# A change to a kernel

A Trainium2 kernel in Tile for eight cores. Each change is traced through the code before it is run; then its result is given, and at the end why.

## The inputs

From the reference program:

~~~python
kernel_name = 'mk_sandwich_d1_jaxref_r8_130b8c'
~~~

The reference program's inputs, by name, type and shape, before any split over the cores:

~~~text
L0_attn_x: bfloat16 [16, 512, 128]
L0_attn_Wq: bfloat16 [128, 128]
L0_attn_bq: bfloat16 [128]
L0_attn_Wk: bfloat16 [128, 128]
L0_attn_bk: bfloat16 [128]
L0_attn_Wv: bfloat16 [128, 128]
L0_attn_bv: bfloat16 [128]
L0_attn_Wp: bfloat16 [128, 128]
L0_attn_bp: bfloat16 [128]
L0_ffn_gate_w: bfloat16 [128, 16]
L0_ffn_gate_b: bfloat16 [16]
L0_ffn_w1: bfloat16 [16, 128, 176]
L0_ffn_b1: bfloat16 [16, 176]
L0_ffn_w3: bfloat16 [16, 128, 176]
L0_ffn_b3: bfloat16 [16, 176]
L0_ffn_w2: bfloat16 [16, 176, 128]
L0_ffn_b2: bfloat16 [16, 128]
L0_ffn_sw1: bfloat16 [128, 352]
L0_ffn_sb1: bfloat16 [352]
L0_ffn_sw3: bfloat16 [128, 352]
L0_ffn_sb3: bfloat16 [352]
L0_ffn_sw2: bfloat16 [352, 128]
L0_ffn_sb2: bfloat16 [128]
~~~

## The kernel

This version passes the check below. Lines that stand in the diff are not repeated here, as marked.

~~~python
import functools
import math
import numpy as np
import concourse.bass as bass
from concourse import mybir
from concourse.kernels.custom_comms.operand import get_peer_info
from concourse.libnrt import ArmIdentity
dt = mybir.dt
AF = mybir.ActivationFunctionType
ALU = mybir.AluOpType
PSUM = bass.MemoryType.PSUM
BF, F32, F16 = dt.bfloat16, dt.float32, dt.float16
NTOK, C, NH, HS = 1024, 128, 16, 8
B, T, NT, HT = 2, 512, 4, 256
E, INTER, NCH = 16, 176, 22
# ... lines 16 to 21 stand in the diff
    p = np.arange(128)
    t = np.arange(T, dtype=np.float64)
    inv = 1.0 / 10000.0 ** (np.arange(HS // 2) * 2.0 / HS)
    ang = t[None, :] * inv[(p % HS) // 2][:, None]
    kmask = ((p[:, None] // HS) % 4 == np.arange(4)[None, :]).astype(np.float64)
    sel = np.zeros((128, 128))
    for e in range(E):
        sel[e, 8 * e : 8 * e + 8] = 1.0
    iota = np.tile(np.arange(E, dtype=np.float64), (128, 1))
    hind = (p[:, None] // HS == np.arange(NH)[None, :]).astype(np.float64)
    parts = [np.cos(ang), np.sin(ang), np.eye(128), sel, kmask, iota, hind]
    return np.concatenate(parts, axis=1).astype(np.float16)
def kernel(tc, ins, outs):
    nc = tc.nc
    out = outs[0][:, :, :].rearrange("b t c -> (b t) c")
    I = {k[3:]: v for k, v in ins.items()}
    V, G, S, PE, SY = nc.vector, nc.gpsimd, nc.scalar, nc.tensor, nc.sync
    with (
        tc.tile_pool(name="const", bufs=1) as cp,
        tc.tile_pool(name="act", bufs=2) as ap,
        tc.tile_pool(name="small", bufs=4) as sp,
        tc.tile_pool(name="work", bufs=3) as wp,
        tc.tile_pool(name="silu", bufs=12) as slp,
        tc.tile_pool(name="exact", bufs=1) as xp,
        tc.tile_pool(name="keep", bufs=4) as xp2,
        tc.tile_pool(name="probs", bufs=8) as ptp,
        tc.tile_pool(name="psS", bufs=2, space=PSUM) as psS,
        tc.tile_pool(name="psA", bufs=1, space=PSUM) as psA,
# ... lines 50 to 56 stand in the diff
        xs = cp.tile([128, B * NT, C], BF, name="xs")
        xin = I["attn_x"][:, :, :].rearrange("b (t p) c -> p (b t) c", p=128)
        SY.dma_start(xs[:, 0:NT, :], xin[:, 0:NT, :])
        tab = const_table()
        ctab = nc.inline_tensor(tab, "ctab")
        cst = cp.tile([128, tab.shape[1]], F16, name="cst")
        wsb = cp.tile([128, 4, C], BF, name="wsb")
        brow = cp.tile([1, 4, C], BF, name="brow")
        wn = ("attn_Wq", "attn_Wk", "attn_Wv", "attn_Wp")
        bn = ("attn_bq", "attn_bk", "attn_bv", "attn_bp")
# ... lines 67 to 81 stand in the diff
        gw = cp.tile([128, E], BF, name="gw")
        SY.dma_start(gw[:], I["ffn_gate_w"][:, :])
        gb = cp.tile([1, E], BF, name="gb")
        SY.dma_start(gb[:], I["ffn_gate_b"][None, :])
        NW = E * INTER
        wraw = [cp.tile([128, SHP + NW], BF, name=f"wraw{i}") for i in range(2)]
        braw = [cp.tile([1, SHP + NW], BF, name=f"braw{i}") for i in range(2)]
# ... lines 89 to 96 stand in the diff
            SY.dma_start(braw[i][:, SHP:], I["ffn_b" + n][:, :].rearrange("e h -> (e h)")[None, :])
            SY.dma_start(wraw[i][:, SHP:].rearrange("d (e h) -> d e h", e=E), I["ffn_w" + n][:, :, :].rearrange("e d h -> d e h"))
        SY.dma_start(sw2[:, 0:2, :], I["ffn_sw2"][0:256, :].rearrange("(c p) d -> p c d", p=128))
        SY.dma_start(sw2[0:96, 2, :], I["ffn_sw2"][256:352, :])
        SY.dma_start(w2s[:], I["ffn_w2"][:, :, :].rearrange("e (r c) d -> (e r) c d", c=NCH))
        b2a = cp.tile([E + 1, C], BF, name="b2a")
        SY.dma_start(b2a[0:E, :], I["ffn_b2"][:, :])
        SY.dma_start(b2a[E : E + 1, :], I["ffn_sb2"][None, :])
        ones = cp.tile([1, T], BF, name="ones")
# ... lines 106 to 113 stand in the diff
        for i in (1, 0):
            for dst, src in ((brot[:, i, :], brow[:, i, :]), (wrot[:, i, :], wsb[:, i, :])):
                d2 = dst.rearrange("p (h two) -> p h two", two=2)
                s2 = src.rearrange("p (h two) -> p h two", two=2)
# ... lines 118 to 155 stand in the diff
        def ln_stats(srcs):
            n = len(srcs)
            st = sp.tile([128, NT, 6], F32, name="st")
            mv = sp.tile([128, NT, 2], F32, name="mv")
            for t, s in enumerate(srcs):
                V.bn_stats(st[:, t, :], s)
                V.bn_aggr(mv[:, t, :], st[:, t, :])
            ve = sp.tile([128, NT], F32, name="ve")
            V.tensor_scalar_add(ve[:, 0:n], mv[:, 0:n, 1], EPS)
            rs = sp.tile([128, NT], F32, name="rs")
            G.tensor_tensor(rs[:, 0:n], ve[:, 0:n], mhalf[:, 0:n], op=ALU.pow)
            return mv, rs
        def normalize(eng, dst, src, mv, rs, t):
            eng.tensor_scalar(dst, src, mv[:, t, 0:1], rs[:, t : t + 1], op0=ALU.subtract, op1=ALU.mult)
        def transposes(srcs):
            pt = psH.tile([128, T], F16, name="h")
            for t, s in enumerate(srcs):
                PE.transpose(pt[:, 128 * t : 128 * t + 128], s, ident)
# ... lines 174 to 228 stand in the diff
            pr = sp.tile([128, 1], F32, name="pr")
            V.tensor_tensor(pr[:], mqk[:, 0:1], mqk[:, 1:2], op=ALU.mult)
            pbd = psH.tile([1, NH], F32, name="h")
            PE.matmul(pbd[:], pr[:], hind32[:], start=True, stop=True)
            bd = sp.tile([1, 1], F32, name="bd")
            V.reduce_max(bd[:], pbd[:], axis=mybir.AxisListType.X)
# ... lines 235 to 242 stand in the diff
        def attend(p):
            b, half = p
            qr, kz, _ = QK[b]
            q0 = HT * half
            av = psA.tile([128, 2, HT], F32, name="av")
            yT = ap.tile([128, HT], F16, name="yT")
            Y[p] = yT
            started = set()
            units = [(kb, ip) for kb in range(2 * half + 1) for ip in range(2)] + [(2 * half + 1, None)]
            for jp in range(2):
                js = (2 * jp, 2 * jp + 1)
                for u, (kb, ip) in enumerate(units):
                    pt = ptp.tile([128, 2, T], BF, name="pt")
                    su = psS.tile([128, 2, T], F32, name="su")
                    iis = (2 * ip, 2 * ip + 1) if ip is not None else range(4)
                    n = T // len(iis)
                    for x, i in enumerate(iis):
                        for jj, j in enumerate(js):
                            PE.matmul(
                                su[:, jj, n * x : n * x + n],
                                kz[32 * j : 32 * j + 32, i, 128 * kb : 128 * kb + 128],
                                qr[32 * j : 32 * j + 32, q0 + HT - n : q0 + HT],
                                start=True,
                                stop=True,
                            )
                    S.activation(pt[:], su[:], AF.Exp, scale=1.0 / math.sqrt(HS))
                    if kb >= 2 * half:
                        m = 2 * len(iis)
                        v = pt[:].rearrange("p j (i q) -> p (j i) q", q=n)[:, :, 0:128]
                        G.affine_select(v, v, pattern=[[0, m], [1, 128]], compare_op=ALU.is_ge, fill=0.0, base=0, channel_multiplier=-1)
                    def values(js=js, pt=pt, kb=kb, iis=iis, n=n, last=(jp == 1 and u == len(units) - 1)):
                        for x, i in enumerate(iis):
                            for k in range(2):
                                for jj, j in enumerate(js):
                                    PE.matmul(
                                        av[32 * j : 32 * j + 32, k, HT - n : HT],
                                        onez[:, i, :] if k else vz[b][:, kb, 4 * j + i, :],
                                        pt[:, jj, n * x : n * x + n],
                                        start=j not in started,
                                        stop=True,
                                        tile_position=(0, 32 * j),
                                        skip_group_check=True,
                                    )
                                    started.add(j)
                        if last:
# ... lines 288 to 295 stand in the diff
            b, half = p
            qr, kr, yT = QK[b][0], QK[b][2], Y[p]
            dq, dk, dv = (dp.tile([C, T], F16, name=f"x{n}{b}{half}") for n in "qkv")
            with tc.If(GUARD[b] == 0):
                SY.dma_start(dq[:], qr[:])
                SY.dma_start(dk[:], kr[:])
                yat = xp.tile([128, 2, C], F16, name="xy")
                for h in range(NH):
                    hs = slice(HS * h, HS * h + HS)
                    for t in range(NT):
                        SY.dma_start(dv[hs, 128 * t : 128 * t + 128].rearrange("d p -> p d"), vz[b][:, t, h, HS * (h % 4) : HS * (h % 4) + HS])
                for h in range(NH):
                    hs = slice(HS * h, HS * h + HS)
                    qt = xp.tile([128, 2, HS], F16, name="xqt")
                    for t in range(2):
                        tt = 2 * half + t
                        SY.dma_start(qt[:, t, :], dq[hs, 128 * tt : 128 * tt + 128].rearrange("d p -> p d"))
                    kb = xp.tile([128, HS, T], F16, name="xkb")
                    SY.dma_start(kb[:], dk[hs, :].unsqueeze(0).to_broadcast([128, HS, T]))
                    vb = xp.tile([128, HS, T], F16, name="xvb")
                    SY.dma_start(vb[:], dv[hs, :].unsqueeze(0).to_broadcast([128, HS, T]))
                    b3 = [128, HS, T]
                    for t in range(2):
                        big = xp.tile(b3, F32, name="xbig")
                        G.tensor_tensor(big[:], kb[:], qt[:, t, :].unsqueeze(2).to_broadcast(b3), op=ALU.mult)
                        sc = xp.tile([128, T], F32, name="xsc")
                        V.reduce_sum(sc[:], big[:].rearrange("p d k -> p k d"), axis=mybir.AxisListType.X)
                        G.affine_select(
                            sc[:],
                            sc[:],
                            pattern=[[-1, T]],
                            compare_op=ALU.is_ge,
                            fill=-1e10,
                            base=HT * half + 128 * t,
                            channel_multiplier=1,
                        )
                        mx = xp.tile([128, 1], F32, name="xmx")
                        V.reduce_max(mx[:], sc[:], axis=mybir.AxisListType.X)
                        V.tensor_scalar(sc[:], sc[:], mx[:], None, op0=ALU.subtract)
                        pe = xp.tile([128, T], F32, name="xpe")
                        G.tensor_tensor(pe[:], base[:, 0:1].to_broadcast([128, T]), sc[:], op=ALU.pow)
                        V.reduce_sum(mx[:], pe[:], axis=mybir.AxisListType.X)
                        V.reciprocal(mx[:], mx[:])
                        big = xp.tile(b3, F32, name="xbig")
                        G.tensor_tensor(big[:], vb[:], pe[:].unsqueeze(1).to_broadcast(b3), op=ALU.mult)
                        o1 = xp.tile([128, HS], F32, name="xo")
                        V.reduce_sum(o1[:], big[:], axis=mybir.AxisListType.X)
                        G.tensor_scalar_mul(yat[:, t, hs], o1[:], mx[:])
                dy = dp.tile([128, 2, C], F16, name=f"xy{b}{half}")
                SY.dma_start(dy[:], yat[:])
# ... lines 346 to 390 stand in the diff
            oh = sp.tile(bc, F32, name="oh")
            oh2 = sp.tile(bc, F32, name="oh2")
# ... lines 393 to 405 stand in the diff
            ex = sp.tile(bc, F32, name="ex")
            V.scalar_tensor_tensor(ex[:], th[:], 1.0, dn[:], op0=ALU.add, op1=ALU.mult)
            sm = sp.tile([128, 2], F32, name="sm")
            V.reduce_sum(sm[:], ex[:], axis=mybir.AxisListType.X)
            V.reciprocal(sm[:], sm[:])
            V.tensor_tensor(oh[:], oh[:], ex[:], op=ALU.mult)
# ... lines 412 to 437 stand in the diff
            groups.append([(w1v[:, :, c], w3v[:, :, c], w2s[:, c, :]) for c in range(c0, min(c0 + 4, NCH))])
        NG = len(groups)
        def up(p, g):
            f = F[p]
            su = psS.tile([128, 4, HT], F32, name="su")
            n = len(groups[g])
            for k, (wa, _, _) in enumerate(groups[g]):
                PE.matmul(su[:, k, :], wa, f["xs1"][:], start=True, stop=True, skip_group_check=True)
# ... lines 446 to 492 stand in the diff
            SY.dma_start(out[row : row + HT, :].rearrange("(p t) c -> p t c", t=2), yfin[p][:])
            for arm in tc.SwitchCoreId([mybir.EngineType.Pool, mybir.EngineType.SP]):
                r = arm.logical % 8
                if r != 0:
                    peer = to_rank0(arm.node_id_4, arm.logical)
                    cc.remote_dma(
                        recv[p][r, :, :].rearrange("(p t) c -> p t c", t=2),
                        yfin[p][:],
                        remote_sem=sem,
                        pid=peer.peer_pid,
                        routing_id=peer.peer_routing_id,
                        dma_engine_mask=peer.peer_dma_mask,
                    )
                else:
                    cc.wait_entry_barrier(synchronizes=[recv[p][:]])
                    n_in = sum(to_rank0(arm.node_id_4, arm.logical + q).peer_dma_mask.bit_count() for q in range(1, 8))
                    cc.wait_inc(sem, n_in, acquire=[recv[p][:]])
                    SY.dma_start(
# ... lines 511 to 586 stand in the diff
    return {a.logical: a.pa for a in arms}
@functools.cache
def to_rank0(node, logical):
    m = logical_map(node)
    return get_peer_info(m[logical], m[logical - logical % 8])
~~~

## The check

Each version is built for the chip and then run in the instruction-level simulator with its race detector on. The run must end, and the outputs must be finite and agree with the reference within bounds. A version can fail by a data race, a semaphore race, a deadlock, NaN or inf, wrong values, a read of memory that it has not written, or a refusal by the build. The simulator fills memory that was never written with NaN and refuses most reads of bytes that still belong to an earlier tile. Tile gives a tile its slot at its first write; tiles of one tag take their slots in the order in which the code first writes them, while other ready work may be reordered; a deadlock over slots is found when the kernel is built.

## Change 1, to the kernel above

~~~diff
--- before.py
+++ after.py
@@ -16,6 +16,7 @@
 SH, SHP = 352, 384
 EPS = 1e-5
 LIMIT = 75.0
+WARM, DELAY = 24, 3
 def input_shard_spec():
     return {"L0_attn_x": (("core_a", "core_b", "hbm"), None, None)}
 def const_table():
@@ -50,7 +51,9 @@
         tc.tile_pool(name="psH", bufs=2, space=PSUM) as psH,
         tc.tile_pool(name="psY", bufs=1, space=PSUM) as psY,
         tc.tile_pool(name="dram", bufs=1, space=bass.MemoryType.DRAM) as dp,
-        tc.manual_schedule(engines={mybir.EngineType.Activation}),
+        tc.manual_schedule(
+            engines={mybir.EngineType.Activation, mybir.EngineType.PE, mybir.EngineType.DVE, mybir.EngineType.Pool}
+        ),
     ):
         zero = cp.tile([128, T], BF, name="zero")
         V.memset(zero[:], 0.0)
@@ -67,15 +70,16 @@
         for i in (0, 1):
             S.dma_start(brow[:, i, :], I[bn[i]][None, :])
         S.dma_start(cst[:], ctab[:, :])
-        for i in range(4):
+        for i in (1, 0, 2):
             SY.dma_start(wsb[:, i, :], I[wn[i]][:, :])
+        SY.dma_start(xs[:, NT:, :], xin[:, NT:, :])
+        SY.dma_start(wsb[:, 3, :], I[wn[3]][:, :])
         for i in (2, 3):
             SY.dma_start(brow[:, i, :], I[bn[i]][None, :])
         o = 2 * T
         cosT, sinT = cst[:, 0:T], cst[:, T:o]
         ident, self_, kmask, iota = cst[:, o : o + 128], cst[0 : E + 1, o + 128 : o + 256], cst[:, o + 256 : o + 260], cst[:, o + 260 : o + 276]
         hind = cst[:, o + 276 : o + 292]
-        SY.dma_start(xs[:, NT:, :], xin[:, NT:, :])
         xr = cp.tile([128, B, 2, 2, C], BF, name="xr")
         for b in range(B):
             SY.dma_start(xr[:, b, :, :, :], I["attn_x"][b, :, :].rearrange("(f p t) c -> p f t c", f=2, t=2))
@@ -89,8 +93,6 @@
         w2s = cp.tile([128, NCH, C], BF, name="w2s")
         sw2 = cp.tile([128, 3, C], BF, name="sw2")
         for i in range(2):
-            G.memset(wraw[i][:, SH:SHP], 0.0)
-            G.memset(braw[i][:, SH:SHP], 0.0)
             n = "13"[i]
             SY.dma_start(wraw[i][:, 0:SH], I["ffn_sw" + n][:, :])
             SY.dma_start(braw[i][:, 0:SH], I["ffn_sb" + n][None, :])
@@ -106,8 +108,12 @@
         V.memset(ones[:], 1.0)
         mhalf = cp.tile([128, NT], F32, name="mhalf")
         V.memset(mhalf[:], -0.5)
-        warm = psY.tile([128, T], F32, name="y")
-        for _ in range(10):
+        vz = [cp.tile([128, NT, NH, 32], F16, name=f"vz{b}") for b in range(B)]
+        for v in vz:
+            V.memset(v[:], 0.0)
+        kzs = [cp.tile([128, 4, T], F16, name=f"kz{b}") for b in range(B)]
+        warm = psH.tile([128, T], F32, name="h")
+        for _ in range(WARM):
             PE.matmul(warm[:], zero[:, 0:128], zero[:], start=True, stop=True)
         wrot = cp.tile([128, 2, C], BF, name="wrot")
         brot = cp.tile([1, 2, C], BF, name="brot")
@@ -118,38 +124,29 @@
                 S.activation(d2[:, :, 0], s2[:, :, 1], AF.Copy, scale=-1.0)
                 S.activation(d2[:, :, 1], s2[:, :, 0], AF.Copy)
         bcp = psA.tile([128, 4], F32, name="av")
-        for i in range(2):
+        for i in (1, 0):
             PE.matmul(bcp[:, 2 * i : 2 * i + 1], brow[:, i, :], ones[:, 0:1], start=True, stop=True, skip_group_check=True)
             PE.matmul(bcp[:, 2 * i + 1 : 2 * i + 2], brot[:, i, :], ones[:, 0:1], start=True, stop=True, skip_group_check=True)
         bcol = cp.tile([128, 4], F32, name="bcol")
-        V.tensor_copy(bcol[:], bcp[:])
         base = cp.tile([128, 2], F32, name="base")
-        G.memset(base[:], math.exp(1.0 / math.sqrt(HS)))
         nmean = cp.tile([128, 128], BF, name="nmean")
-        G.memset(nmean[:], -1.0 / C)
         inv1 = cp.tile([1, 128], BF, name="inv1")
-        G.memset(inv1[:], 1.0 / C)
+        hind32 = cp.tile([128, NH], F32, name="hind32")
+        onez = cp.tile([128, 4, 32], F16, name="onez")
         wfold = [cp.tile([128, SHP + NW], F16, name=f"wfold{i}") for i in range(2)]
         wpc = cp.tile([128, C], F16, name="wpc")
         bpc = cp.tile([1, C], F16, name="bpc")
-        for dst, src, n in ((wpc, wsb, 128), (bpc, brow, 1)):
-            wm = cp.tile([n, 1], F32, name=f"wm{n}")
-            V.reduce_sum(wm[:], src[:, 3, :], axis=mybir.AxisListType.X)
-            V.tensor_scalar_mul(wm[:], wm[:], 1.0 / C)
-            V.tensor_scalar(dst[:], src[:, 3, :], wm[:], None, op0=ALU.subtract)
-        hind32 = cp.tile([128, NH], F32, name="hind32")
-        G.tensor_copy(hind32[:], hind)
-        vz = []
-        kzs = []
-        for b in range(B):
-            v = cp.tile([128, NT, NH, 32], F16, name=f"vz{b}")
-            V.memset(v[:], 0.0)
-            vz.append(v)
-            kzs.append(cp.tile([128, 4, T], F16, name=f"kz{b}"))
-        onez = cp.tile([128, 4, 32], F16, name="onez")
-        G.memset(onez[:], 0.0)
-        for i in range(4):
-            G.memset(onez[:, i, HS * i : HS * i + HS], 1.0)
+        def pool_constants():
+            G.memset(onez[:], 0.0)
+            for i in range(4):
+                G.memset(onez[:, i, HS * i : HS * i + HS], 1.0)
+            G.memset(base[:], math.exp(1.0 / math.sqrt(HS)))
+            G.memset(nmean[:], -1.0 / C)
+            G.memset(inv1[:], 1.0 / C)
+            for i in range(2):
+                G.memset(wraw[i][:, SH:SHP], 0.0)
+                G.memset(braw[i][:, SH:SHP], 0.0)
+            G.tensor_copy(hind32[:], hind)
         PIECES = ((0, 0), (1, 0), (0, 1), (1, 1))
         yfin = {p: cp.tile([128, 2, C], BF, name=f"yfin{p[0]}{p[1]}") for p in PIECES}
         recv = {p: dp.tile([8, HT, C], BF, name=f"recv{p[0]}{p[1]}") for p in PIECES}
@@ -174,55 +171,83 @@
             return pt[:, 0 : 128 * len(srcs)]
         X2, QK, GUARD, Y, F = {}, {}, {}, {}, {}
         GENG = (mybir.EngineType.SP, mybir.EngineType.DVE, mybir.EngineType.Pool)
-        def prologue(b):
-            x4 = [xs[:, NT * b + t, :] for t in range(NT)]
-            mv, rs = ln_stats(x4)
+        def stats0(b):
+            return ln_stats([xs[:, NT * b + t, :] for t in range(NT)])
+        def make_xT(b, mv, rs):
             xn = ap.tile([128, NT, C], F16, name="xn")
             for t in range(NT):
-                normalize(G if b else V, xn[:, t, :], x4[t], mv, rs, t)
-            xT = ap.tile([128, T], F16, name="xT")
-            pt = transposes([xn[:, t, :] for t in range(NT)])
+                normalize(G if b else V, xn[:, t, :], xs[:, NT * b + t, :], mv, rs, t)
+            return transposes([xn[:, t, :] for t in range(NT)])
+        def project(b, i, m, xT):
+            p1 = psH.tile([128, T], F32, name="h") if b else psS.tile([128, T], F32, name="su")
+            PE.matmul(p1[:], (wrot if m else wsb)[:, i, :], xT[:], start=True, stop=True)
+            return p1
+        def rope(b, i, m, p1):
+            bc, tr = bcol[:, 2 * i + m : 2 * i + m + 1], sinT if m else cosT
+            t1 = wp.tile([128, T], F16, name="t1")
             if b == 0:
-                S.activation(xT[:], pt, AF.Copy)
+                S.activation(t1[:], p1[:], AF.Identity, bias=bc)
+                V.tensor_tensor(t1[:], t1[:], tr, op=ALU.mult)
             else:
-                V.tensor_copy(xT[:], pt)
-            rot = {}
-            kz = kzs[b]
-            def mask_k(i):
-                V.tensor_scalar_mul(kz[:, i, :], rot[1][:], kmask[:, i : i + 1])
-            for i in (1, 0):
-                ts = []
-                for m, (w, tr) in enumerate(((wsb, cosT), (wrot, sinT))):
-                    p1 = psH.tile([128, T], F32, name="h") if b else psS.tile([128, T], F32, name="su")
-                    PE.matmul(p1[:], w[:, i, :], xT[:], start=True, stop=True)
-                    bc = bcol[:, 2 * i + m : 2 * i + m + 1]
-                    t1 = wp.tile([128, T], F16, name="t1")
-                    if b == 0:
-                        S.activation(t1[:], p1[:], AF.Identity, bias=bc)
-                        t2 = wp.tile([128, T], F16, name="t2")
-                        V.tensor_tensor(t2[:], t1[:], tr, op=ALU.mult)
-                        ts.append(t2)
-                    else:
-                        V.scalar_tensor_tensor(t1[:], p1[:], bc, tr, op0=ALU.add, op1=ALU.mult)
-                        ts.append(t1)
-                r = ap.tile([128, T], F16, name=f"rot{i}")
-                V.tensor_tensor(r[:], ts[0][:], ts[1][:], op=ALU.add)
-                rot[i] = r
-                mask_k(1 - i)
-            mask_k(2)
-            mask_k(3)
+                V.scalar_tensor_tensor(t1[:], p1[:], bc, tr, op0=ALU.add, op1=ALU.mult)
+            return t1
+        def rotated(i, ts):
+            r = ap.tile([128, T], F16, name=f"rot{i}")
+            V.tensor_tensor(r[:], ts[0][:], ts[1][:], op=ALU.add)
+            return r
+        def mask_k(b, kr, i):
+            V.tensor_scalar_mul(kzs[b][:, i, :], kr[:], kmask[:, i : i + 1])
+        def project_v(xT):
             pv = psH.tile([128, NT, C], F32, name="h")
             for t in range(NT):
                 PE.matmul(pv[:, t, :], xT[:, 128 * t : 128 * t + 128], wsb[:, 2, :], start=(t == 0), stop=False, skip_group_check=True)
                 PE.matmul(pv[:, t, :], ones[:, 0:128], brow[:, 2, :], start=False, stop=True, skip_group_check=True)
+            return pv
+        def place_v(b, pv):
             v = vz[b][:]
             V.tensor_copy(
                 bass.AP(v.tensor, v.offset, [v.ap[0], [128, 4 * NT], [32 + HS, 4], [1, HS]]),
                 pv[:].rearrange("p t (j i d) -> p (t j) i d", i=4, d=HS),
             )
-            QK[b] = (rot[0], kz, rot[1])
-        def guard(b):
-            qr, _, kr = QK[b]
+        def prologue():
+            st = [stats0(b) for b in range(B)]
+            pt = make_xT(0, *st[0])
+            V.tensor_copy(bcol[:], bcp[:])
+            xT = ap.tile([128, T], F16, name="xT")
+            S.activation(xT[:], pt, AF.Copy)
+            pk = [project(0, 1, m, xT) for m in range(2)]
+            pt1 = make_xT(1, *st[1])
+            kr = rotated(1, [rope(0, 1, m, pk[m]) for m in range(2)])
+            mask_k(0, kr, 0)
+            pq = [project(0, 0, m, xT) for m in range(2)]
+            pv = project_v(xT)
+            qr = rotated(0, [rope(0, 0, m, pq[m]) for m in range(2)])
+            QK[0] = (qr, kzs[0], kr)
+            for i in range(1, 4):
+                mask_k(0, kr, i)
+            pool_constants()
+            return second(pt1, pv, qr, kr)
+        def second(pt, pv0, qr0, kr0):
+            xT = ap.tile([128, T], F16, name="xT")
+            V.tensor_copy(xT[:], pt)
+            place_v(0, pv0)
+            pk = [project(1, 1, m, xT) for m in range(2)]
+            yield
+            kr = rotated(1, [rope(1, 1, m, pk[m]) for m in range(2)])
+            pq = [project(1, 0, m, xT) for m in range(2)]
+            yield
+            for i in range(4):
+                mask_k(1, kr, i)
+            yield
+            qr = rotated(0, [rope(1, 0, m, pq[m]) for m in range(2)])
+            QK[1] = (qr, kzs[1], kr)
+            pv = project_v(xT)
+            yield
+            place_v(1, pv)
+            yield
+            yield from guard(0, qr0, kr0)
+            yield from guard(1, qr, kr)
+        def guard(b, qr, kr):
             mqk = sp.tile([128, 2], F32, name="mqk")
             for i, r in enumerate((qr, kr)):
                 V.tensor_reduce(mqk[:, i : i + 1], r[:], mybir.AxisListType.X, ALU.max, apply_absolute_value=True)
@@ -235,8 +260,10 @@
             fl = sp.tile([1, 1], dt.int32, name="flag")
             V.tensor_single_scalar(fl[:], bd[:], LIMIT * math.sqrt(HS), op=ALU.is_le)
             GUARD[b] = nc.values_load(fl[:], engines=GENG, min_val=0, max_val=1)
+            yield
         count = [0]
         pending = []
+        chains = []
         def flush(everything=False):
             while pending and (everything or pending[0][0] <= count[0]):
                 pending.pop(0)[1]()
@@ -288,8 +315,9 @@
                             rc = ap.tile([128, HT], F32, name="rc")
                             V.reciprocal(rc[:], av[:, 1, :])
                             V.tensor_tensor(yT[:], av[:, 0, :], rc[:], op=ALU.mult)
+                            chains.append(chain(p))
                     count[0] += 1
-                    pending.append((count[0] + 2, values))
+                    pending.append((count[0] + DELAY, values))
                     flush()
                     yield
         def exact(p):
@@ -346,45 +374,59 @@
                 for t in range(2):
                     for c in (slice(0, 64), slice(64, 128)):
                         SY.dma_start(yT[c, 128 * t : 128 * t + 128], dy[:, t, c].rearrange("p c -> c p"))
-        def epilogue(p):
+        def chain(p):
             b, half = p
             yTv = Y[p][:].rearrange("c (p t) -> c t p", t=2)
+            yield
+            exact(p)
+            yield
             po = psH.tile([128, 2, C], F32, name="h")
             for t in range(2):
                 PE.matmul(po[:, t, :], yTv[:, t, :], wpc[:], start=(t == 0), stop=False, skip_group_check=True)
                 PE.matmul(po[:, t, :], ones[:, 0:128], bpc[:], start=False, stop=True, skip_group_check=True)
+            yield
             mv, rs = ln_stats([po[:, t, :] for t in range(2)])
+            yield
+            yield
             x2 = xp2.tile([128, 2, C], F32, name="x2")
             for t in range(2):
                 V.scalar_tensor_tensor(x2[:, t, :], po[:, t, :], rs[:, t : t + 1], xr[:, b, half, t, :], op0=ALU.mult, op1=ALU.add)
             X2[p] = x2
             mv, rs = ln_stats([x2[:, t, :] for t in range(2)])
+            yield
+            yield
             xn = ap.tile([128, 2, C], F16, name="xn2")
             for t in range(2):
                 normalize(V, xn[:, t, :], x2[:, t, :], mv, rs, t)
+            yield
             pt = transposes([xn[:, t, :] for t in range(2)])
+            yield
             xT = xp2.tile([128, HT], F16, name="xT2")
             V.tensor_copy(xT[:], pt)
             xs1 = xp2.tile([128, HT], F16, name="xs1")
             V.tensor_scalar_add(xs1[:], xT[:], 1.0)
-            F[p] = dict(xT=xT, xs1=xs1, s={})
-        def gate(p):
-            f = F[p]
-            xT = f["xT"]
+            f = F[p] = dict(xs1=xs1, s={})
+            yield
             bc = [128, 2, E]
             pg = psH.tile(bc, F32, name="h")
             for t in range(2):
                 PE.matmul(pg[:, t, :], xT[:, 128 * t : 128 * t + 128], gw[:], start=(t == 0), stop=False, skip_group_check=True)
                 PE.matmul(pg[:, t, :], ones[:, 0:128], gb[:], start=False, stop=True, skip_group_check=True)
+            yield
             lg = sp.tile(bc, F32, name="lg")
             V.tensor_copy(lg[:], pg[:])
             mx = sp.tile([128, 2, 8], F32, name="mx")
             ix = sp.tile([128, 2, 8], dt.uint32, name="ix")
             for t in range(2):
                 V.max(mx[:, t, :], lg[:, t, :])
+            dl = sp.tile(bc, F32, name="dl")
+            V.tensor_tensor(dl[:], lg[:], mx[:, :, 0:1].to_broadcast(bc), op=ALU.subtract)
             for t in range(2):
                 V.max_index(ix[:, t, :], mx[:, t, :], lg[:, t, :])
-            V.tensor_tensor(lg[:], lg[:], mx[:, :, 0:1].to_broadcast(bc), op=ALU.subtract)
+            yield
+            th = sp.tile(bc, F32, name="th")
+            S.activation(th[:], dl[:], AF.Tanh, scale=0.5)
+            yield
             ixf = sp.tile([128, 2, 2], F32, name="ixf")
             V.tensor_copy(ixf[:], ix[:, :, 0:2])
             iob = iota.unsqueeze(1).to_broadcast(bc)
@@ -393,13 +435,8 @@
             V.tensor_tensor(oh[:], iob, ixf[:, :, 0:1].to_broadcast(bc), op=ALU.is_equal)
             V.tensor_tensor(oh2[:], iob, ixf[:, :, 1:2].to_broadcast(bc), op=ALU.is_equal)
             V.tensor_tensor(oh[:], oh[:], oh2[:], op=ALU.add)
-            f.update(lg=lg, oh=oh)
-        def weigh(p):
-            f = F[p]
-            lg, oh = f["lg"], f["oh"]
-            bc = [128, 2, E]
-            th = sp.tile(bc, F32, name="th")
-            S.activation(th[:], lg[:], AF.Tanh, scale=0.5)
+            yield
+            yield
             dn = sp.tile(bc, F32, name="dn")
             V.tensor_scalar(dn[:], th[:], -1.0, 1.0, op0=ALU.mult, op1=ALU.add)
             V.reciprocal(dn[:], dn[:])
@@ -412,26 +449,36 @@
             cw = sp.tile([128, 2, E + 1], F16, name="cw")
             V.memset(cw[:, :, E : E + 1], 1.0)
             V.tensor_tensor(cw[:, :, 0:E], oh[:], sm[:].unsqueeze(2).to_broadcast(bc), op=ALU.mult)
+            yield
             pc = psH.tile([E + 1, HT], F16, name="h")
             for t in range(2):
                 PE.transpose(pc[:, 128 * t : 128 * t + 128], cw[:, t, :], ident)
+            yield
             cwT = xp2.tile([E + 1, HT], F16, name="cwT")
             V.tensor_copy(cwT[:], pc[:])
+            yield
             pb = psH.tile([128, HT], F32, name="h")
             PE.matmul(pb[:], self_, cwT[:], start=True, stop=True)
+            yield
             cwb = xp2.tile([128, HT], BF, name="cwb")
             V.tensor_copy(cwb[:], pb[:])
             f.update(cwb=cwb, cwT=cwT)
+            yield
         def prepare():
+            for dst, src, n in ((wpc, wsb, 128), (bpc, brow, 1)):
+                wm = cp.tile([n, 1], F32, name=f"wm{n}")
+                V.reduce_sum(wm[:], src[:, 3, :], axis=mybir.AxisListType.X)
+                V.tensor_scalar_mul(wm[:], wm[:], 1.0 / C)
+                V.tensor_scalar(dst[:], src[:, 3, :], wm[:], None, op0=ALU.subtract)
+            yield
             for c0 in range(0, SHP + NW, T):
                 n = min(T, SHP + NW - c0)
                 for i in range(2):
-                    pool, nm = (psY, "y") if i else (psH, "h")
-                    pw = pool.tile([128, T], F32, name=nm)
+                    pw = psH.tile([128, T], F32, name="h")
                     PE.matmul(pw[:, 0:n], nmean[:], wraw[i][:, c0 : c0 + n], start=True, stop=False)
                     PE.matmul(pw[:, 0:n], inv1[:], braw[i][:, c0 : c0 + n], start=False, stop=True)
                     V.tensor_tensor(wfold[i][:, c0 : c0 + n], pw[:, 0:n], wraw[i][:, c0 : c0 + n], op=ALU.add)
-                    yield
+                yield
         w1v, w3v = (w[:, SHP:].rearrange("d (p c) -> d p c", c=NCH) for w in wfold)
         groups = [[(wfold[0][:, 128 * k : 128 * k + 128], wfold[1][:, 128 * k : 128 * k + 128], sw2[0 : min(128, SH - 128 * k), k, :]) for k in range(3)]]
         for c0 in range(0, NCH, 4):
@@ -446,47 +493,58 @@
             s = slp.tile([128, 4, HT], BF, name="s")
             S.activation(s[:, 0:n, :], su[:, 0:n, :], AF.Silu)
             f["s"][g] = s
-        def down(p, g, pool=False):
-            f = F[p]
-            if g == 0:
-                f["y"] = psY.tile([128, 2, C], F32, name="y")
-            y, s = f["y"], f["s"].pop(g)
-            n = len(groups[g])
-            a = wp.tile([128, 4, HT], BF, name="a")
-            for k0 in range(0, n, 2):
-                m = min(2, n - k0)
+        pairs = [(g, k0, min(2, len(groups[g]) - k0)) for g in range(NG) for k0 in range(0, len(groups[g]), 2)]
+        def down(p, pool_of):
+            y = None
+            late = []
+            def out(g, k0, m, a):
+                for k in range(m):
+                    wo = groups[g][k0 + k][2]
+                    for t in range(2):
+                        PE.matmul(
+                            y[:, t, :],
+                            a[0 : wo.shape[0], k, 128 * t : 128 * t + 128],
+                            wo,
+                            start=(g == 0 and k0 == 0 and k == 0 and t == 0),
+                            stop=False,
+                            skip_group_check=True,
+                        )
+            for n, (g, k0, m) in enumerate(pairs):
+                while p not in F or g not in F[p]["s"] or (g and "cwb" not in F[p]):
+                    yield False
+                f = F[p]
+                if y is None:
+                    y = ybank[:, PIECES.index(p) % 2, :, :]
+                s = f["s"][g]
                 pg = psH.tile([128, 2, HT], F32, name="h")
                 for k in range(m):
                     PE.matmul(pg[:, k, :], groups[g][k0 + k][1], f["xs1"][:], start=True, stop=True, skip_group_check=True)
-                V.tensor_tensor(a[:, k0 : k0 + m, :], pg[:, 0:m, :], s[:, k0 : k0 + m, :], op=ALU.mult)
-            if g:
-                a2 = wp.tile([128, 4, HT], BF, name="a2")
-                (G if pool else V).tensor_tensor(
-                    a2[:, 0:n, :], a[:, 0:n, :], f["cwb"][:].unsqueeze(1).to_broadcast([128, n, HT]), op=ALU.mult
-                )
-                a = a2
-            for k, (_, _, wo) in enumerate(groups[g]):
-                for t in range(2):
-                    PE.matmul(
-                        y[:, t, :],
-                        a[0 : wo.shape[0], k, 128 * t : 128 * t + 128],
-                        wo,
-                        start=(g == 0 and k == 0 and t == 0),
-                        stop=(g == NG - 1 and k == n - 1),
-                        skip_group_check=True,
-                    )
-            if g == 1:
-                for t in range(2):
-                    PE.matmul(y[:, t, :], f["cwT"][:, 128 * t : 128 * t + 128], b2a[:], start=False, stop=False, skip_group_check=True)
-        def finish(p):
-            y, x2 = F[p]["y"], X2[p]
+                a = wp.tile([128, 2, HT], BF, name="a")
+                V.tensor_tensor(a[:, 0:m, :], pg[:, 0:m, :], s[:, k0 : k0 + m, :], op=ALU.mult)
+                if g:
+                    a2 = wp.tile([128, 2, HT], BF, name="a2")
+                    eng = G if pool_of(n) else V
+                    eng.tensor_tensor(a2[:, 0:m, :], a[:, 0:m, :], f["cwb"][:].unsqueeze(1).to_broadcast([128, m, HT]), op=ALU.mult)
+                    a = a2
+                late.append((n + (2 if pool_of(n) else 1), (g, k0, m, a)))
+                while late and late[0][0] <= n:
+                    out(*late.pop(0)[1])
+                yield True
+            for t in range(2):
+                PE.matmul(y[:, t, :], f["cwT"][:, 128 * t : 128 * t + 128], b2a[:], start=False, stop=False, skip_group_check=True)
+            for _, x in late:
+                out(*x)
+            yield True
+            x2 = X2[p]
             mv, rs = ln_stats([y[:, t, :] for t in range(2)])
+            yield True
             tmp = ap.tile([128, 2, C], F32, name="tmp")
             for t in range(2):
                 normalize(V, tmp[:, t, :], y[:, t, :], mv, rs, t)
             V.tensor_tensor(yfin[p][:], tmp[:], x2[:], op=ALU.add)
+            send(p)
         col = tc.collective(replica_groups=[list(range(8))], shared_outs=[recv[p][:] for p in PIECES], sems=4)
-        def send(cc, p):
+        def send(p):
             b, half = p
             sem = cc.sems[PIECES.index(p)]
             row = T * b + HT * half
@@ -511,76 +569,59 @@
                         out.rearrange("(r n) c -> r n c", r=8)[1:8, row : row + HT, :].rearrange("r t c -> r (t c)"),
                         recv[p][1:8, :, :].rearrange("r t c -> r (t c)"),
                     )
-        pa, pb_, pc_, pd = PIECES
-        prep = prepare()
+        ybank = psY.tile([128, 2, 2, C], F32, name="y")
+        units = {p: attend(p) for p in PIECES}
+        n_units = {p: 14 if p[1] else 6 for p in PIECES}
+        side = []
+        busy = {}
+        downs = (x for p in PIECES for x in down(p, lambda n: busy[p](n)))
+        def advance(gens):
+            for g in list(gens):
+                if next(g, "done") == "done":
+                    gens.remove(g)
+        def step(middle):
+            for g in chains[1:]:
+                for _ in range(2):
+                    if next(g, "done") == "done":
+                        chains.remove(g)
+                        break
+            first = chains[0:1]
+            advance(first)
+            middle()
+            advance(first)
+            if chains and not first:
+                chains.pop(0)
+        def slot(item=None):
+            if item is not None:
+                item()
+            step(lambda: (advance(side), next(downs, None)))
+        def attention(p, n):
+            for _ in range(n):
+                slot(lambda: next(units[p]))
+        def feed(p):
+            for g in range(NG):
+                while p not in F:
+                    slot()
+                slot(lambda: up(p, g))
         with col as cc:
-            prologue(0)
-            first = attend(pa)
-            for k in range(6):
-                next(first)
-                if k == 0:
-                    prologue(1)
-            guard(0)
-            stream = (None for p in PIECES[1:] for _ in attend(p))
-            def steps(n):
-                for _ in range(n):
-                    next(stream, None)
-            steps(2)
-            exact(pa)
-            epilogue(pa)
-            steps(2)
-            gate(pa)
-            guard(1)
-            steps(4)
-            exact(pb_)
-            epilogue(pb_)
-            for _ in prep:
-                pass
-            steps(6)
-            weigh(pa)
-            steps(6)
+            pa, pb, pc, pd = PIECES
+            busy.update({pa: lambda n: False, pb: lambda n: False, pc: lambda n: n % 2, pd: lambda n: n % 2})
+            side.append(prologue())
+            attention(pa, 6)
+            side.append(prepare())
+            attention(pb, 6)
+            attention(pc, 5)
+            feed(pa)
+            attention(pc, 9)
             flush(True)
-            exact(pc_)
-            epilogue(pc_)
-            gate(pb_)
-            for g in range(NG):
-                up(pa, g)
-            weigh(pb_)
-            gate(pc_)
-            for g in range(NG):
-                down(pa, g, g in (2, 4))
-            for g in range(NG):
-                up(pb_, g)
-            finish(pa)
-            send(cc, pa)
-            steps(4)
-            weigh(pc_)
-            for g in range(NG):
-                down(pb_, g, g in (2, 4))
-                steps(1)
-            finish(pb_)
-            send(cc, pb_)
-            steps(99)
+            feed(pb)
+            attention(pd, 14)
             flush(True)
-            exact(pd)
-            epilogue(pd)
-            gate(pd)
-            for g in range(NG):
-                up(pc_, g)
-                if g > 0:
-                    down(pc_, g - 1, g - 1 in (2, 4, 5))
-            up(pd, 0)
-            up(pd, 1)
-            weigh(pd)
-            down(pc_, NG - 1)
-            finish(pc_)
-            send(cc, pc_)
-            for g in range(NG):
-                if g + 2 < NG:
-                    up(pd, g + 2)
-                down(pd, g, g in (1, 3, 5))
-            finish(pd)
-            send(cc, pd)
+            feed(pc)
+            feed(pd)
+            more = [True]
+            while more[0] is not None:
+                step(lambda: more.__setitem__(0, next(downs, None)))
 @functools.cache
 def logical_map(node):
     arms = [ArmIdentity(k + 128 * node, n=512) for k in range(128)]
~~~

### Trace

1. The diff, in order.
- `WARM, DELAY = 24, 3`; `manual_schedule` now covers PE, DVE and Pool as well as Activation.
- Loads reordered on SP; `xs[:, NT:]` moves ahead of `wsb[:, 3]`.
- Pool memsets of `wraw`, `braw`, `onez`, `base`, `nmean`, `inv1` and the `hind32` copy move into `pool_constants()`; `vz`, `kzs` move up; `warm` moves from tag "y" to tag "h".
- `prologue` is split into helpers and a generator `second`; `guard` yields.
- `chain` merges exact, epilogue, gate and weigh, with yields; new tile `dl`.
- `prepare` also makes `wpc`, `bpc`, and uses only "h".
- `down` becomes a generator over pairs with a `late` list; all pieces share `ybank`.
- A driver of `slot`, `step`, `feed` replaces the fixed order.

2. Who writes the moved constants before their reads? `side.append(prologue())` calls an ordinary function: it has no yield and returns `second(...)`. It therefore emits `pool_constants()` and sets `QK[0]` before the first `next(units[p])`. `onez` is first read by values at count 4, `nmean` in prepare at slot 8, `hind32` in guard at slot 6. `wpc` and `bpc` are made at slot 7. Each write precedes its read in program order.

3. Is `vz[0]`, `QK[1]` or `GUARD` used too early? The calls of `second` run as follows: 1 `place_v(0)` and pk; 2 kr, pq; 3 masks; 4 qr, `QK[1]`, pv; 5 `place_v(1)`; 6 guard(0); 7 guard(1). One call falls in each slot. Piece (0,0) has 6 units, so (1,0) starts at slot 7 with `QK[1]` set at slot 4. The first values flush at count 1+3=4. The chain of pa is appended at count 9 and its `exact` runs in the same slot, after `GUARD[0]`. That of pb is appended at 15, after `GUARD[1]`. These close.

4. PSUM space: `su` is 2×2 banks, "av" 1, "h" 2, "y" 1, so 8 banks. `ybank` [128,2,2,128] F32 is 2048 B, exactly one bank.

5. "h" has two slots, and PE and DVE now follow program order. Can a third tile be needed while two are held by readers emitted later? In the prologue the tiles are warm, pt, pt1, pv. warm and pt are finished with by earlier instructions when pt1 and pv need slots. pt1 and pv are both read at the top of call 1, before pk takes two. pk is read before pq, pq before pv. No other user exists before guard.

6. Chain steps: N3 writes `po`, N6 last reads it; N9/N10 pt, N11/N12 pg, N17/N18 pc, N19/N20 pb. The first chain does an odd N before middle and an even N after. For pa: slot 10 N3, slot 11 N6, slot 13 N9–N10, slot 14 N11–N12, slot 17 N17–N18, slot 18 N19–N20. `prepare` folds in slots 8 to 14; `for c0 in range(0, SHP + NW, T)` over 3200 gives 7 trips. In slot 10, `po` holds one slot while `pw` for i=0 and i=1 each follow with their DVE read at once, so both pass through the other slot. Tile's slots come from a free pool, so the second `pw` takes the slot just released.

7. Two chains at once: pb joins at slot 15 in `chains[1:]`, with two nexts before the first chain. Slot 16 holds pb's `po` (N3, N4) while pa does N15, N16 without "h"; slot 17 does pb N5, N6, which emits the last read, before pa's N17. Slot 18: pb N7, N8, pa N19 plus down's `pg`, so two live. Slot 19: pb N9 and N10 together. From slot 20 pb is alone with down. Later pc (slot 34) and pd (slot 55) each run as the only chain, with one `pg` per middle. At most two are held; no cycle.

8. "s" has 12 slots. NCH=22 gives NG=7 and 13 pairs per piece. pa: ups in slots 18–24, downs 18–30, tail to 33. pb: ups 34–40, downs 34–46. pc: ups 55–61, downs 55–67; pd enters `F` at N10, slot 59, so its ups run 62–68. During 62–68 pc's groups drain at about one per two slots, so live tiles stay under 12. `cwb` of pa arrives at slot 18, of pd at 64; its Tanh is at slot 61, not behind any `s` needing it.

9. "a" and "a2" have three slots. With `n % 2`, an odd n is due at n+2 and the next even one also at n+2. At step n+2 the tiles n, n+1, n+2 are live, then the first two are consumed: exactly 3. For group 0, n=1 keeps `a` itself until step 3; n=1, 2 and 3 fit. "probs" holds at most 4 or 5 of 8, also across `feed(pa)`.

10. `ybank`: does the start of pb clear pa's sum? `start=` is true only for g, k0, k, t all 0, and clears the whole bank's bits, not the data (the Trainium skill, PSUM page). `downs` runs pieces one after another, so all matmuls of pa, its stats and its `normalize` are emitted before pb's first matmul. t=1 and each later product find clear or set bits as intended. DVE reading pa's half against PE writing pb's is a same-bank pair inside one tile, which Tile orders. No matmul carries `stop=True` now; the same skill page says `last_mm` has no effect, and every one has `skip_group_check=True`.

11. Names and operands: `out` inside `down` is local, and `send` uses the kernel's `out`; `cc` is bound before any down runs. The late-bound `p` in the lambda stays right because pieces are sequential. `sw2` piece k=2 has 96 rows and `a[0:96]` is used. Pool's compute touches only SBUF (`a`, `cwb`, `xs`, `xn` among others). `dl` is separate, so `max_index` still reads unchanged `lg`. `late` is emptied after the bias product, so no product is lost. `f["s"][g]` is set before the `while` lets a pair through.

12. av, one slot: `bcp` is read by the `bcol` copy in prologue; pa's last read comes at count 9 and pb's first write at 10; pb's at 15 and pc's at 16; `flush(True)` closes pc before pd. Ordered.

13. yT has two buffers: pc's is written at the flush before slot 34, after pa's chain ended at 19. The rot tiles have two buffers for two batches. The last loop ends when `downs` returns None; a stalled down yields False, so chains go on advancing.

14. Weighing: no fault found. The riskiest access is "h" with `po` held across middles at slots 10 and 11, closed by the immediate read `V.tensor_tensor(wfold[i][:, c0 : c0 + n], pw[:, 0:n]` and the free pool. Next is the shared `ybank`, closed by the sequential `downs`. The forecast is a pass, with residual doubt on slot cycles.

Verdict before the run: it passes the check (chance of passing: 70 in 100).

### Result

The version passed the check.

## Why change 1 passed

A near version read memory that it had not written, or went out of bounds:

~~~text
concourse.bass_interp.WorkerFailure: Worker process crashed during simulation: 1 (exit code 1), 2 (exit code 1), 3 (exit code 1), 4 (exit code 1), 5 (exit code 1), 6 (exit code 1), 7 (exit code 1), 8 (exit code 1)
Worker 1 raised RuntimeError: Attempt to read data for sbuf tensor wfold0_234 (id: 35) accessed memory that's partially uninitialized
(The other workers' errors are in this exception's `raised`, and on stderr.)
~~~

From that version to this one:

~~~diff
--- before.py
+++ after.py
@@ -479,5 +479,5 @@
                     PE.matmul(pw[:, 0:n], inv1[:], braw[i][:, c0 : c0 + n], start=False, stop=True)
                     V.tensor_tensor(wfold[i][:, c0 : c0 + n], pw[:, 0:n], wraw[i][:, c0 : c0 + n], op=ALU.add)
-                    yield
+                yield
         w1v, w3v = (w[:, SHP:].rearrange("d (p c) -> d p c", c=NCH) for w in wfold)
         groups = [[(wfold[0][:, 128 * k : 128 * k + 128], wfold[1][:, 128 * k : 128 * k + 128], sw2[0 : min(128, SH - 128 * k), k, :]) for k in range(3)]]
~~~

One place that a one-line change breaks is the deadline for `wfold`. `prepare` is pulled forward once per slot by `advance(side)`, while `feed(pa)` starts `up` at a fixed slot. The attention calls before it take 6 + 6 + 5 = 17 slots and `F` already holds pa, so `up(pa, 0)` falls in slot 18 and `up(pa, 1)` in slot 19, each before that slot's `advance(side)`. Group 1 reads `w1v[:, :, c]` for c = 0 to 3, columns 384 + 22p + c, the last being 3181, so it needs the final chunk `c0` = 3072.

In the passing version `yield` stands after the loop over `i`. Slot 7 makes `wpc` and `bpc`, and slots 8 to 14 write all seven chunks of both arrays.

In the near version `yield` stood inside that loop: 14 folds, in slots 8 to 21. `wfold0`'s last chunk is the thirteenth, in slot 20. At slot 19 only columns 0 to 3071 were written. That fits the message, "`wfold0_234` ... partially uninitialized"; that `up(pa, 1)` is the reader is likely, since the message names no instruction.

The deciding rule is Tile's: a read waits only for writes that the code issues before it. In the near version no write of the columns from 3072 on precedes that read in program order, so nothing can make it wait. The check then refuses the read.

On a chip. No chip run of this version is shown, and a pass in the simulator leaves that open.

The trace in hindsight. The deciding numbers stand in steps 6 and 8: `prepare` folds "in slots 8 to 14" and pa's "ups in slots 18–24". Both recount correctly, but no step set them against each other for `wfold`. Step 2 tests the moved constants, `wpc` and `bpc`, and omits `wfold`; step 14 names tag "h" and `ybank` as the riskiest places. The outcome was therefore reached without naming the margin that the near version loses. Step 10's "No matmul carries `stop=True` now" is read of the products into `ybank` alone; other matmuls, such as those of `up`, still carry it. The pass settles the open doubt over slot cycles on "h" for this build. The forecast does not rest on left-out lines.

To carry over. When a generator stepped once per slot produces data for a consumer at a fixed slot, count its yields and compare the slot of its last write with the slot of the first read that spans the whole buffer, here a strided view needing the final chunk.
